# A change to a kernel

A Trainium2 kernel in raw Bass. Each change is traced through the code before it is run; then its result is given, and at the end why.

## The inputs

From the reference program:

~~~python
kernel_name = 'mk_decoder_preln_d1_seqx_r4_7b4e37'
~~~

The reference program's inputs, by name, type and shape:

~~~text
x: float32 [2, 512, 1024]
ctx_4096: float32 [2, 1024, 1024]
L0_attn_Wq: float32 [1024, 4096]
L0_attn_Wk: float32 [1024, 1024]
L0_attn_Wv: float32 [1024, 1024]
L0_attn_Wo: float32 [4096, 1024]
L0_xattn_x1_scale: float32 [1]
L0_xattn_x1_zp: float32 [1]
L0_xattn_x2_scale: float32 [1]
L0_xattn_x2_zp: float32 [1]
L0_ffn_A_w: float32 [512, 1024]
L0_ffn_B_w: float32 [1024, 512]
L0_ffn_Wq_w: float32 [16, 1024]
L0_ffn_keys: float32 [64, 16]
~~~

## The kernel

This version passes the check below. Parts that the changes do not touch are left out, as marked.

~~~python
from contextlib import ExitStack
import numpy as np
import concourse.bass as bass
from concourse import mybir
BACC = {"dynamic_dma_scratch_size": 2048}
P = 128
ALU = mybir.AluOpType
ACT = mybir.ActivationFunctionType
F32 = mybir.dt.float32
F32R = mybir.dt.float32r
BF16 = mybir.dt.bfloat16
HEAD = 128
# ... lines 13 to 49 left out
UNITS = 64
HALVES = 16
SEQ = ("P1", "P6", "P2", "P7", "P5", "P4", "P3")
NARROW_HEADS = ([("q", h) for h in range(4, 16, 2)] + [("k", 4)] + [("q", h) for h in range(16, 26, 2)] + [("k", 6)]
                + [("q", h) for h in range(26, 32, 2)])
NARROW = len(NARROW_HEADS)
JOBS = 7 * NARROW
PLACES = [(1, 1)] + [(u, p) for u in range(2, UNITS)
                     for p in ((0, 1, 2) if u in (3, 5, 8, 12, 16) else (0,) if u in (50, 52, 55) else (0, 1))]
JOB_AT = {pl: j for j, pl in enumerate(PLACES[:JOBS])}
JOB_UNIT = [u for u, p in PLACES[:JOBS]]
LAST_JOB_UNIT = JOB_UNIT[-1]
SHORT = [u for u in range(2, LAST_JOB_UNIT + 1) if (u, 1) not in JOB_AT]
# ... lines 63 to 65 left out
PAIRS = 8
FIRST_STEPS = 2 * PAIRS
STEP_AT = {(u, p): 2 * n + p for n, u in enumerate(range(UNITS + 1 - PAIRS, UNITS + 1)) for p in (0, 1)}
# ... lines 69 to 71 left out
def build(nc, x, ctx_in, Wq, Wk, Wv, Wo, x1s, x1z, x2s, x2z, A_w, B_w, Wr, keys, cos_in, sin_in, out):
# ... lines 73 to 76 left out
    H = S
# ... lines 78 to 86 left out
    with ExitStack() as whole:
        sb, _ = hold(whole)
        ident = sb("ident", [P, P], F32)
        late = sb("late", [P, 2, P], BF16)
        identb, one = late[:, 0, :], late[:, 1, :]
        pair_kept = late[:].rearrange("p n c -> p (n c)").bitcast(F32)
# ... lines 93 to 103 left out
        o_dram = {n: nc.dram_tensor(f"o_{n}", [2 * PAIRS, P, H], F32, kind="Internal").ap()
# ... lines 105 to 112 left out
        with ExitStack() as second:
# ... lines 114 to 128 left out
            n_u = sb2("n_u", [P, 2, H], F32)
# ... lines 130 to 141 left out
            narrow = (nraw, ((hi_a, hi_b), (lo_a, lo_b)), n_u, n_turn, n_sin, n_ta, n_p1)
        with ExitStack() as third:
# ... lines 144 to 146 left out
            w00 = sb3("w00", [P, 2 * PAIRS, H], F32)
# ... lines 148 to 150 left out
            oa = [sb3(f"oa_{n}", [P, 2, 2, H], F32R) for n in ("hi", "lo")]
            p1 = sb3("p1", [P, TPB, H], F32)
            ob = [sb3(f"ob_{n}", [P, 2, 2, H], F32R) for n in ("hi", "lo")]
            oraw = sb3("oraw", [P, 2, 2, H], F32)
            outp = (w00, w11, w10, w01, oa, p1, ob, oraw)
# ... lines 156 to 159 left out
        with ExitStack() as es:
# ... lines 161 to 171 left out
            with ExitStack() as sems:
                attention(nc, hold(es), sems, x_t, Wq, Wk, Wv, Wo, cos_in, sin_in, (x1s, x1z, x2s, x2z),
                          ctx_in.rearrange("b k n -> (b k) n"), qk_dram, v_dram, o_dram, A_w, B_w, pair_kept, proj, heads,
# ... lines 175 to 216 left out
def attention(nc, held, es, x_t, Wq, Wk, Wv, Wo, cos_in, sin_in, quant_in, ctx_rows, qk_dram, v_dram, o_dram,
# ... lines 218 to 225 left out
    nraw, nrings, n_u, n_turn, n_sin, n_ta, n_p1 = narrow
    w00, w11, w10, w01, oa, p1, ob, oraw = outp
# ... lines 228 to 259 left out
    job_done, job_p1, job_read, turn_made = sem("job_done"), sem("job_p1"), sem("job_read"), sem("turn_made")
# ... lines 261 to 263 left out
    o_in = [sem(f"o_in{n}") for n in range(2)]
    fa_hi, fb_hi, fa_lo, fb_lo = sem("fa_hi"), sem("fb_hi"), sem("fa_lo"), sem("fb_lo")
    first_done, first_read = sem("first_done"), sem("first_read")
    oa_hi, ob_hi, oa_lo, ob_lo = sem("oa_hi"), sem("ob_hi"), sem("oa_lo"), sem("ob_lo")
    step_done, out_read, wt_first, wt_sum = sem("step_done"), sem("out_read"), sem("wt_first"), sem("wt_sum")
    Z2, R2 = scal[:, 3:4], calc[:, 1:2]
    def as32(ap):
        return ap.bitcast(F32)
# ... lines 272 to 315 left out
    def jobs_of(u):
        return [JOB_AT[u, p] for p in (0, 1, 2) if (u, p) in JOB_AT]
# ... lines 318 to 322 left out
    def turning_job(u):
        return 7 * panel_of("q", 4 * (u // 8) + u % 4) + 5 + batch_of(u) if u >= 8 else None
    def steps_of(u):
        return [STEP_AT[u, p] for p in (0, 1) if (u, p) in STEP_AT]
    def job_bank(j):
        return banks[:, 6 + j % 2, :]
# ... lines 329 to 338 left out
    def made_half(b, i):
        return (n_u[:, 1, :] if i else n_sin[:]) if b else n_turn[:, i, :]
# ... lines 341 to 347 left out
        k = 4 * (u // 8) + u % 4
        return k // (2 * PAIRS), k % (2 * PAIRS)
    def o_names(u):
        return O_STORES[batch_of(u), o_place(u)[0]]
    def o_count(u):
        return 16 * sum(len(o_names(v)) for v in range(u % 2, u + 1, 2))
    def score_tile(i):
        s, c = SCORE_AT[i]
        return score[:, s, c:c + P * (i + 1)]
    def step_bank(m, t):
        return banks[:, 4 * (m % 2) + t, :]
    def step_banks(m, tp):
        return banks[:, 4 * (m % 2) + 2 * tp:4 * (m % 2) + 2 * tp + 2, :]
    def w01_pair(q):
# ... lines 362 to 367 stand in the diff
    block = es.enter_context(nc.Block())
    @block.sync
    def _(sp):
        def load_w(s, names):
            W, col = (Wk, 0) if s == 0 else (Wq, 0) if s in TURNED else (Wv, s // 2)
            for name in names:
                f0 = col * 512 + int(name[1]) * 256
                k0 = int(name[2]) * 512
                sp.dma_start(quarter(s, name).rearrange("p (k c) -> p k c", k=KH),
                             W[k0:k0 + 512, f0:f0 + 256].rearrange("(k p) c -> p k c", p=P)
                             ).then_inc(w_in[s % 2][QUARTER[name]], 16)
        def store(s, c, fb):
            n = tile_no(s, c, fb)
            i, j = int(c[1]), int(c[2])
# ... lines 382 to 400 left out
        def load_q(u):
            if u >= 2:
                sp.wait_ge(q_lo, u - 1)
            if u >= 8:
                sp.wait_ge(q_kept[batch_of(u)], 64 * (panel_of("q", 4 * (u // 8) + u % 4) + 1))
            sp.dma_start(q_raw[:, u % 2, :], qk_dram[GROUPS + 4 * (u // 8) + u % 4, batch_of(u)]
                         ).then_inc(q_in[u % 2], 16)
# ... lines 408 to 415 left out
        def keep_turned(j):
# ... lines 417 to 420 left out
            sp.wait_ge(turn_made, 2 * e + b + 1)
# ... lines 422 to 425 left out
        def keep_out(u):
# ... lines 427 to 429 left out
            for name in o_names(u):
                sp.dma_start(o_dram[name][o_place(u)[1]], o_st[u % 2][:]).then_inc(o_kept[u % 2], 16)
# ... lines 432 to 436 left out
        def load_wo_early(n):
            which, q = WO_PIECES[n]
            if q == 0:
                sp.wait_ge(job_done, JOBS - (4, 1, 3, 0)[which])
            if which == 0:
                load_wo(w00, 0, 0, w00_in[q // 4], q)
            elif which == 1:
                load_wo(w10, 2 * PAIRS, 0, w10_in[q // 4], q)
            elif which == 2:
                load_wo(w11, 2 * PAIRS, 1, w_in[q // 4][q % 4], q)
            else:
                load_wo(w01, 0, 1, w01_in[q // 4], q)
        def load_first(f):
            if f == 0:
# ... lines 451 to 461 stand in the diff
            m, q = s // PAIRS, s % PAIRS
            if s < 2:
                sp.wait_ge(fa_lo, FIRST_STEPS - 1 + s)
            else:
                sp.wait_ge(oa_lo, s - 1)
            name = {"P2": "A01", "P3": "S4", "P6": "S2", "P7": "S3", "P5": "S1", "P4": "N11"}[OUT[m]]
            if q == 0 and name[0] == "S":
                sp.wait_ge(s_added[name], 16 * {"S1": 3, "S2": 7, "S3": 4, "S4": 10}[name])
            elif q == PAIRS - 2 and name in ("S1", "S2", "S4"):
                sp.wait_ge(s_added[name], 16 * {"S1": 4, "S2": 8, "S4": 12}[name])
# ... lines 472 to 478 stand in the diff
                sp.wait_ge(c_quant, n - 1)
            sp.dma_start(raw[:, n % 2, :], ctx_rows[n * P:(n + 1) * P, :]).then_inc(ctx_in[n % 2], 16)
        for t in range(TPB):
            sp.dma_start(resid[:, t, :], x_t[t]).then_inc(x_in[t], 16)
        load_w(0, ("A00", "A01"))
        for t in range(TPB, TT):
            sp.dma_start(resid[:, t, :], x_t[t]).then_inc(x_in[t], 16)
        load_w(1, ("A00",))
        load_w(0, ("A10", "A11"))
        load_w(1, ("A01", "A10", "A11"))
        sp.dma_start(cos[:], cos_in).then_inc(tables_in, 16)
        sp.dma_start(sin[:], sin_in).then_inc(tables_in, 16)
        for n, v in enumerate(quant_in):
            sp.dma_start(scal[:, n:n + 1], v.rearrange("(a b) -> a b", a=1).to_broadcast([P, 1])).then_inc(scal_in, 16)
        for s, c in BLOCKS:
            if (s, c) == (LASTP, "C10"):
# ... lines 495 to 497 left out
                load_kv(0)
                load_q(0)
                load_q(1)
            if (s, c) == (LASTP, "C01"):
                load_q(2)
            store(s, c, 0)
            store(s, c, 1)
            if s + 2 < PANELS and c == "C10":
                sp.wait_ge(w_lo, AT[s, "P4"] + 1)
                load_w(s + 2, ("A11", "A10"))
            if s + 2 < PANELS and c == "C11":
                sp.wait_ge(w_lo, AT[s, "P3"] + 1)
                load_w(s + 2, ("A00", "A01"))
            if (s, c) == (LASTP, "C10"):
# ... lines 512 to 524 stand in the diff
                keep_turned(JOB_AT[u - 1, 0])
            if tight:
                load_q(u + 2)
            if u == LAST_JOB_UNIT + 1:
                load_first(3)
            if u % 4 == 1 and half_of(u) + 1 < HALVES:
                load_kv(half_of(u) + 1)
# ... lines 532 to 539 stand in the diff
                if (u - 1, p) in JOB_AT:
                    keep_turned(JOB_AT[u - 1, p])
            for f in steps_of(u + 1):
                if f >= 4:
                    load_first(f)
            if u > LAST_JOB_UNIT + 1:
                keep_out(u - 2)
            if u > JOB_UNIT[JOBS - 5]:
                for n in range(early, min(early + 2, EARLY)):
                    load_wo_early(n)
                early = min(early + 2, EARLY)
        load_step(0)
        load_step(1)
        keep_out(UNITS - 2)
        keep_out(UNITS - 1)
        sp.wait_ge(mix_done, UNITS)
        for n in range(early, EARLY):
            load_wo_early(n)
        for s in range(2, STEPS):
# ... lines 559 to 563 left out
            if s == 4 * PAIRS - 4:
                sp.wait_ge(o_kept[0], o_count(UNITS - 2))
# ... lines 566 to 581 left out
    def _(pool):
        link = Links(pool, pool_link)
# ... lines 584 to 589 left out
        def w_low(n):
            s, p = ORDER[n]
            pool.wait_ge(w_hi, n + 1)
            nc.gpsimd.tensor_tensor(wring[:, 1, n % 3, :], factor(s, p), as32(wring[:, 0, n % 3, :]),
# ... lines 594 to 617 left out
        def k_low(h):
            pool.wait_ge(kv_hi, 2 * h + 1)
            nc.gpsimd.tensor_tensor(kT[1][:, h % 2, :], kv_raw[:, 0, :], as32(kT[0][:, h % 2, :]),
                                    ALU.subtract).then_inc(kv_lo, 1)
        def v_low(h):
            pool.wait_ge(kv_hi, 2 * h + 2)
            nc.gpsimd.tensor_tensor(vv[1][:, h % 2, :, :], kv_raw[:, 1, :].rearrange("p (j c) -> p j c", c=HEAD),
                                    as32(vv[0][:, h % 2, :, :]), ALU.subtract).then_inc(kv_lo, 1)
        def q_low(u):
            pool.wait_ge(q_hi, u + 1)
            nc.gpsimd.tensor_tensor(qh[1][:, u % 2, :], q_raw[:, u % 2, :], as32(qh[0][:, u % 2, :]),
                                    ALU.subtract).then_inc(q_lo, 1)
        def narrow_low(j):
            pool.wait_ge(n_hi, j + 1)
            nc.gpsimd.tensor_tensor(split(n_ring(1, j)), n_factor(j), split(as32(n_ring(0, j))), ALU.subtract
# ... lines 633 to 653 left out
        def turn_added(j):
# ... lines 655 to 657 left out
            pool.wait_ge(job_read, 6 * e + j % 7)
            x, y = made_half(b, 0), made_half(b, 1)
            if b:
                nc.gpsimd.tensor_tensor(x, q_made[:, 1, :], x, ALU.subtract)
                nc.gpsimd.tensor_tensor(y, y, q_made[:, 0, :], ALU.add).then_inc(turn_made, 1)
            else:
                nc.gpsimd.tensor_tensor(x, x, q_made[:, 0, :], ALU.subtract)
                nc.gpsimd.tensor_tensor(y, q_made[:, 1, :], y, ALU.add).then_inc(turn_made, 1)
        def accumulate(name, source, g, before):
# ... lines 667 to 669 left out
            nc.gpsimd.dma_start(out=o_dram[name][k:k + 4].rearrange("k p c -> (k p) c"),
                                in_=o_dram[source][k:k + 4].rearrange("k p c -> (k p) c"),
                                accum_op=ALU.add, max_dma_last_dim=8192).then_inc(s_added[name], 16)
        def accumulate_negated(g, n):
            if n == 0:
                for v in (8 * g + 6, 8 * g + 7):
                    pool.wait_ge(o_kept[v % 2], o_count(v))
            if g < 4:
                accumulate(("S4", "S2", "S3")[n], "S1", g, g)
            else:
                accumulate(("S4", "S2", "S1")[n], "N11", g, (4 + 2 * (g - 4) + 1, g, g - 4)[n])
        def accumulate_plain(g):
            for n in (8 * g + 2, 8 * g + 3):
                pool.wait_ge(o_kept[n % 2], o_count(n))
# ... lines 684 to 690 stand in the diff
        w_low(1)
        w_low(2)
        weight_sum(0, "S1")
        w_low(3)
        pool.wait_ge(ln_out_v, 5)
        weight_sum(0, "S3")
        for t in range(TPB):
            t1(t)
        pool.wait_ge(t_sum, 2 * TPB)
        w_low(4)
        for t in range(TPB):
            t4(t)
        weight_sum(0, "S2")
        for n in range(5, len(ORDER)):
# ... lines 705 to 721 left out
        for u in range(UNITS):
            if (u - 1, 0) in JOB_AT and u - 1 < LAST_JOB_UNIT and u % 4 != 3:
                turn_added(JOB_AT[u - 1, 0])
            if u == LAST_JOB_UNIT + 1:
                first_low(1)
            if u >= 1 and u + 1 < UNITS:
# ... lines 728 to 730 left out
            for p in (1, 2):
                if (u - 1, p) in JOB_AT:
                    turn_added(JOB_AT[u - 1, p])
            for j in jobs_of(u + 1)[1:]:
                narrow_low(j)
            if u == LAST_JOB_UNIT:
                first_low(0)
                turn_added(JOBS - 1)
            elif u == LAST_JOB_UNIT + 1:
# ... lines 740 to 744 left out
            if u % 4 == 2:
                if (u, 0) in JOB_AT:
                    turn_added(JOB_AT[u, 0])
# ... lines 748 to 773 left out
    def _(act):
        link = Links(act, act_link)
# ... lines 776 to 793 left out
        def fill_high(f):
            act.wait_ge(fill_turned, f + 1)
            nc.scalar.copy(fill_place(f, 0), fill_bank(f)).then_inc(fill_hi, 1)
        def w_high(n):
# ... lines 798 to 804 left out
            nc.scalar.copy(wring[:, 0, n % 3, :], factor(s, p)).then_inc(w_hi, 1)
        def keep_p1(s, fbs=(0, 1)):
            for fb in fbs:
                act.wait_ge(p_done, done(s, "P1", fb))
                nc.scalar.copy(p1_copy(s, fb), alpha(s, fb)).then_inc(p1_read, 1)
        def k_high(h):
            act.wait_ge(kv_in, 32 * h + 32)
            nc.scalar.copy(kT[0][:, h % 2, :], kv_raw[:, 0, :]).then_inc(kv_hi, 1)
        def v_high(h):
            nc.scalar.copy(vv[0][:, h % 2, :, :], kv_raw[:, 1, :].rearrange("p (j c) -> p j c", c=HEAD)
                           ).then_inc(kv_hi, 1)
        def q_high(u):
# ... lines 817 to 819 left out
            nc.scalar.copy(qh[0][:, u % 2, :], q_raw[:, u % 2, :]).then_inc(q_hi, 1)
        def narrow_high(j):
            e, p = j // 7, SEQ[j % 7]
            if j < 2:
                act.wait_ge(p_done, done(LASTP, "P4", 1))
            elif j < 4:
                act.wait_ge(p_done, done(LASTP, "P5", 1))
            else:
                act.wait_ge(job_done, j - 3)
            if p in ("P1", "P2", "P4"):
                act.wait_ge(n_in[e % 2][int(FACTOR[p][2])], 16 * (e // 2 + 1))
            else:
                act.wait_ge(n_sum, 4 * e + SUMS[{"P6": "S2", "P7": "S3", "P5": "S1", "P3": "S4"}[p]])
            nc.scalar.copy(split(n_ring(0, j)), n_factor(j)).then_inc(n_hi, 1)
        def keep_job(j):
            if SEQ[j % 7] == "P1":
                act.wait_ge(job_done, j + 1)
# ... lines 837 to 852 stand in the diff
                nc.scalar.copy(p1[:, 2 + n, :], banks[:, 6 + n, :]).then_inc(first_read, 1)
        def step_high(s):
            m, q = s // PAIRS, s % PAIRS
            act.wait_ge(o_in[s % 2], 16 * (FIRST_STEPS // 2 + s // 2 + 1))
            if s < 2:
# ... lines 858 to 864 stand in the diff
                act.wait_ge(w_in[q // 4][q % 4], 16 * (PANELS // 2) + 16)
            elif OUT[m] == "P5":
                act.wait_ge(wt_first, q + 1)
            else:
                act.wait_ge(wt_sum, PAIRS * {"P6": 0, "P7": 1, "P4": 2}[OUT[m]] + q + 1)
            nc.scalar.copy(ob[0][:, s % 2, :, :], out_factor(m, q)).then_inc(ob_hi, 1)
        def probs_high(u):
            for c in range(3):
                act.wait_ge(turn_done, 3 * u + c + 1)
                if c == 0 and u > 0:
                    act.wait_ge(mix_done, u)
                nc.scalar.copy(pT[0][:, chunk_at(u, c):chunk_at(u, c) + CHUNK_WIDTH[c]],
                               turned_chunk(turned, mixed, c)).then_inc(pT_hi, 1)
        def exps(u):
# ... lines 879 to 940 left out
        q_high(0)
        v_high(0)
        q_high(1)
        for u in range(UNITS):
            if u > 0:
                probs_high(u - 1)
                for p in (1, 2):
                    if (u - 1, p) in JOB_AT:
                        keep_job(JOB_AT[u - 1, p])
                if u + 1 < UNITS:
                    q_high(u + 1)
            if u == LAST_JOB_UNIT + 1:
                first_high(1)
            if u not in SHORT:
# ... lines 955 to 960 stand in the diff
                    narrow_high(j)
            if u > 0:
# ... lines 963 to 969 stand in the diff
            if (u + 1, 1) in STEP_AT and u > LAST_JOB_UNIT:
                first_high(STEP_AT[u + 1, 1])
            if u % 4 == 2 and half_of(u) + 1 < HALVES:
                k_high(half_of(u) + 1)
                v_high(half_of(u) + 1)
        probs_high(UNITS - 1)
        step_high(0)
        keep_out(UNITS - 1)
        keep_second_pass()
        for s in range(1, STEPS):
            step_high(s)
            n = s - 4 * PAIRS
            if 1 <= n:
                keep_ctx(n - 1)
# ... lines 984 to 993 left out
    def _(dve):
        link = Links(dve, dve_link)
# ... lines 996 to 1008 left out
        def fill_low(f):
            dve.wait_ge(fill_hi, f + 1)
            nc.vector.tensor_tensor(fill_place(f, 1), fill_bank(f), as32(fill_place(f, 0)),
# ... lines 1012 to 1075 left out
            if s in TURNED:
                c01_sum(s, fb)
                c01_turn(s, fb)
            else:
                dve.wait_ge(p_done, done(s, "P3", fb))
                dve.wait_ge(u_read, 4 * s + fb + 1)
                slot_free(n)
                nc.vector.tensor_tensor(qst[slot_of(n)], gamma(s, fb), u_copy(s, 2, fb), ALU.add).then_inc(made, 1)
        def job_turned(b, with_sin, with_cos):
            nc.vector.tensor_tensor(with_sin, b, sin[:], ALU.mult)
            nc.vector.tensor_tensor(with_cos, b, cos[:], ALU.mult).then_inc(job_read, 1)
        def read_begun(u):
            return u in SHORT and (u - 1, 1) in JOB_AT and SEQ[JOB_AT[u - 1, 1] % 7] == "P5"
        def begin_read(j):
            e = j // 7
# ... lines 1091 to 1096 stand in the diff
                return
            dve.wait_ge(job_done, j + 1)
            dve.wait_ge(job_p1, e + 1)
            if p == "P6":
                nc.vector.tensor_tensor(n_u[:, 0, :], b, n_p1[:], ALU.add).then_inc(job_read, 1)
            elif p == "P7":
                if e:
                    dve.wait_ge(q_kept[1], 64 * e)
                nc.vector.tensor_tensor(n_u[:, 1, :], b, n_p1[:], ALU.add).then_inc(job_read, 1)
            elif p == "P2":
                if e:
                    dve.wait_ge(q_kept[0], 64 * e)
                job_turned(b, made_half(0, 1), made_half(0, 0))
            elif p == "P5":
                if not begun:
                    begin_read(j)
                link(nc.vector.tensor_tensor(b, b, n_u[:, 1, :], ALU.add))
                job_turned(b, made_half(1, 0), made_half(1, 1))
            elif p == "P4":
                if e:
                    dve.wait_ge(turn_made, 2 * e)
                else:
                    for n in (2, 3):
                        dve.wait_ge(st[n], 16 * ((TILES - 8) // 4 + 4))
# ... lines 1121 to 1129 stand in the diff
            dve.wait_ge(root_ready, h + 3)
            row_scale_out(nc, lnw, rstd, ts, link)
            link(nc.vector.tensor_scalar(scl[:, 0, ts], rstd[:, ts], calc[:, 0:1], None, ALU.mult))
            link(nc.vector.tensor_tensor(lnw[:, 2, ts], moments[:, ts, 0], scl[:, 0, ts], ALU.mult))
            nc.vector.tensor_scalar(scl[:, 1, ts], lnw[:, 2, ts], -1.0, scal[:, 1:2], ALU.mult,
                                    ALU.add).then_inc(scl_done, 1)
        def probs_low(u):
            for c in range(3):
                sl = slice(chunk_at(u, c), chunk_at(u, c) + CHUNK_WIDTH[c])
                dve.wait_ge(pT_hi, 3 * u + c + 1)
                nc.vector.tensor_tensor(pT[1][:, sl], turned_chunk(turned, mixed, c), as32(pT[0][:, sl]),
                                        ALU.subtract).then_inc(pT_lo, 1)
        def peaks(u):
            for n, i in enumerate(TILE_ORDER):
                w = P * (i + 1)
# ... lines 1145 to 1154 left out
        def normalise(u):
            dve.wait_ge(exp_done, 4 * u + 1)
            nc.vector.reciprocal(inv[:, 3:4], total[:, 3:4]).then_inc(inv_done, 1)
            if read_begun(u):
                begin_read(JOB_AT[u - 1, 1])
# ... lines 1160 to 1162 left out
            dve.wait_ge(o_copied, u)
            dve.wait_ge(mix_done, u + 1)
            link(nc.vector.tensor_copy(pair_kept, turned[:, 1, P:2 * P]))
            nc.vector.tensor_tensor(mixed[:, H - P:H], mixed[:, H - P:H], pair_kept, ALU.add)
            nc.vector.tensor_tensor(o_st[0][:, H - P:H], o_st[0][:, H - P:H], turned[:, 1, 0:P],
                                    ALU.subtract if batch_of(u) else ALU.add).then_inc(pair_added, 1)
        def first_weight_low(f):
            q = f % PAIRS
            dve.wait_ge(fb_hi, f + 1)
            nc.vector.tensor_tensor(ob[1][:, f % 2, :, :], w00[:, 2 * q:2 * q + 2, :], as32(ob[0][:, f % 2, :, :]),
                                    ALU.subtract).then_inc(fb_lo, 1)
        def keep_first_pass():
            dve.wait_ge(first_done, PAIRS)
            for n in range(2):
                nc.vector.tensor_copy(p1[:, n, :], banks[:, 6 + n, :]).then_inc(first_read, 1)
# ... lines 1178 to 1184 stand in the diff
                                    ALU.subtract).then_inc(ob_lo, 1)
        def wt(m, q):
            b00, b10, b11, b01 = (w00[:, 2 * q:2 * q + 2, :], w10[:, 2 * q:2 * q + 2, :], w11[:, 2 * q:2 * q + 2, :],
                                  w01_pair(q))
            if m == 0:
                dve.wait_ge(w01_in[q // 4], 64)
                nc.vector.tensor_tensor(b01, b01, b00, ALU.subtract).then_inc(wt_first, 1)
            elif m == 1:
                dve.wait_ge(wt_first, q + 1)
                nc.vector.tensor_tensor(b11, b11, b01, ALU.subtract).then_inc(wt_sum, 1)
            elif m == 2:
                dve.wait_ge(wt_sum, q + 1)
                nc.vector.tensor_tensor(b00, b11, b00, ALU.subtract).then_inc(wt_sum, 1)
            else:
# ... lines 1199 to 1316 left out
        for u in range(UNITS):
            if u > 0:
# ... lines 1319 to 1321 left out
                if u == LAST_JOB_UNIT + 3:
                    first_weight_low(STEP_AT[u, 1])
                probs_low(u - 1)
            peaks(u)
            if u == 0:
                c11(LASTP, 1)
            if u == 1:
                c01(LASTP, 1)
            if u in SHORT:
                normalise(u)
            if (u - 1, 2) in JOB_AT:
                read_job(JOB_AT[u - 1, 2])
            elif (u - 1, 1) in JOB_AT:
                read_job(JOB_AT[u - 1, 1], read_begun(u))
            if (u, 1) in STEP_AT and u != LAST_JOB_UNIT + 3:
# ... lines 1337 to 1348 stand in the diff
                keep_first_pass()
            if (u + 1, 0) in STEP_AT:
                first_weight_low(STEP_AT[u + 1, 0])
        probs_low(UNITS - 1)
        first_weight_low(FIRST_STEPS - 1)
        for s in range(STEPS):
            m, q = s // PAIRS, s % PAIRS
            step_low(s)
            if 4 <= s < 4 + PAIRS:
                wt(0, s - 4)
            if 1 <= m < 4:
                wt(m, q)
            elif m >= 4:
                quant_ctx(s - 4 * PAIRS)
# ... lines 1363 to 1382 left out
    def _(pe):
# ... lines 1384 to 1507 left out
        def job(j):
# ... lines 1509 to 1512 left out
            elif i < 2:
                pe.wait_ge(job_read, 6 * (e - 1) + 5 + i)
            elif i == 2:
                pe.wait_ge(job_p1, e + 1)
            else:
                pe.wait_ge(job_read, 6 * e + i - 2)
            opens = p in ("P1", "P6", "P5", "P3")
            for k in range(KH):
                for n, (a, c) in enumerate(PASSES):
                    ins = nc.tensor.matmul(job_bank(j), n_ring(a, j)[:, k * P:(k + 1) * P], xc[:, XI[p], c, k, :],
                                           start=(opens and k == 0 and n == 0), stop=(k == KH - 1 and n == 2),
                                           skip_group_check=True)
            ins.then_inc(job_done, 1)
        def first_step(f):
            q = f % PAIRS
            pe.wait_ge(fa_lo, f + 1)
            pe.wait_ge(fb_lo, f + 1)
            if f == 0:
                pe.wait_ge(job_read, 6 * NARROW)
            if f == PAIRS:
                pe.wait_ge(first_read, 2)
            for k in range(2):
                for n in range(2):
                    for i, (a, c) in enumerate(PASSES):
                        ins = nc.tensor.matmul(banks[:, 6 + n, :], oa[a][:, f % 2, k, n * P:(n + 1) * P],
                                               ob[c][:, f % 2, k, :], start=(q == 0 and k == 0 and i == 0),
                                               stop=(q == PAIRS - 1 and k == 1 and i == 2), skip_group_check=True)
            ins.then_inc(first_done, 1)
        def place(u, n):
            if (u, n) in JOB_AT:
                job(JOB_AT[u, n])
            if (u, n) in STEP_AT:
                first_step(STEP_AT[u, n])
        def step(s):
# ... lines 1547 to 1549 left out
            if s == 0:
                pe.wait_ge(pT_lo, 3 * UNITS)
                pe.wait_ge(masked_done, 4 * UNITS)
            if s == PAIRS:
                pe.wait_ge(o_copied, UNITS)
# ... lines 1555 to 1557 left out
            for k in range(2):
                for t in range(TPB):
                    for i, (a, c) in enumerate(PASSES):
                        ins = nc.tensor.matmul(step_bank(m, t), oa[a][:, s % 2, k, t * P:(t + 1) * P],
                                               ob[c][:, s % 2, k, :], start=(q == 0 and k == 0 and i == 0),
# ... lines 1563 to 1585 left out
        product(0, "P5", (0,))
        fills(range(26, 28))
        product(0, "P5", (1,))
        for s, p in ORDER[5:-2]:
            product(s, p)
        product(LASTP, "P5", (0,))
        for u in range(UNITS):
            scores(u)
            if u == 0:
                product(LASTP, "P5", (1,))
                product(LASTP, "P3", (0,))
            if u == 1:
                product(LASTP, "P3", (1,))
            place(u - 1, 2)
            place(u, 0)
# ... lines 1601 to 1608 stand in the diff
            step(s)
        pe.wait_ge(out_read, 10)
        pe.wait_ge(one_made, 1)
def ln_bank(score, turned, n):
    b = score[:, n % 4, :] if n % 4 < 3 else turned[:, 0, :]
    return b.rearrange("p (k c) -> p k c", c=P)
def turned_chunk(turned, mixed, c):
    return turned[:, c, :] if c < 2 else mixed[:, 0:256]
def mix_and_experts(nc, held, es, out_t, Wr, keys, bT, resid, ident, identb, stats, moments, rstd, lnw, mean_rstd,
                    scal, calc, scl, one, raw, a_rows, b_rows, q2, ctx_pairs, q1, row_sum, banks, KT, TT, TPB, H):
    sb, sem = held
    D = KT * P
    N = EXPERTS * RANK
    NT = N // P
    NB = TT // TPB
# ... lines 1624 to 1738 left out
    def _(act):
# ... lines 1740 to 1750 left out
        def copy_turned(t):
            act.wait_ge(q_turned, t + 1)
            if t == 2:
                act.wait_ge(p_done, PB["mul", 2 * (t - 2) + 1] + 1)
            nc.scalar.copy(q1T[:, t % 2, :, :], qb).then_inc(q_copied, 1)
        def high(kind, f):
            act.wait_ge(f_turned, LB[kind, f] + 1)
            if kind == "x" and f >= 2:
                act.wait_ge(z_done, f // 2)
            if kind == "z" and f >= 1:
                act.wait_ge(p_done, PB["out", 2 * f - 1] + 1)
            if kind == "k":
                nc.scalar.copy(keysT[:], filled(kind, f)[0:ROUTER, 0, 0:EXPERTS]).then_inc(f_hi, 1)
            else:
                nc.scalar.copy(target(kind, f)[0], filled(kind, f)).then_inc(f_hi, 1)
        def read_product(t):
            for half in range(2):
                m = 2 * t + half
                act.wait_ge(p_done, PB["mul", m] + 1)
                act.wait_ge(row_done, t + 1)
                if m >= 2:
                    act.wait_ge(m_added, m - 1)
                nc.scalar.activation(part[:, half, :], pb[PB["mul", m] % 2], ACT.Identity,
                                     bias=rowterm[:, t:t + 1], scale=S12).then_inc(m_read, 1)
# ... lines 1775 to 1788 left out
            act.wait_ge(peak_done, t + 1)
            nc.scalar.activation(weight[:, 0, :], seen[:], ACT.Exp, bias=peak[:, 0:1]).then_inc(exp_done, 1)
        def highs(kind, fills):
            for f in fills:
                high(kind, f)
        column_term(0)
        column_term(1)
        copy_turned(0)
        column_term(2)
        column_term(3)
        highs("a", range(2))
        copy_turned(1)
        high("a", 2)
        scale_tile(2)
# ... lines 1803 to 1817 stand in the diff
        root(1)
        highs("b", range(2, 4))
        read_product(2)
        normalise(1)
        highs("b", range(4, 6))
        exponentials(0)
        highs("x", (2, 3))
        high("z", 0)
        root(2)
        normalise(2)
        highs("b", range(6, 8))
        read_product(3)
        scale_tile(4)
        exponentials(1)
        highs("x", (4, 5))
        read_product(4)
        root(3)
        high("z", 1)
        normalise(3)
        scale_tile(5)
        for i in range(2, TT):
# ... lines 1839 to 1842 left out
            if 2 < i < TT - AHEAD:
                read_product(i + AHEAD)
            if i > 2:
                high("z", i - 1)
# ... lines 1847 to 1855 left out
        high("z", TT - 1)
    @block.vector
    def _(dve):
        link = Links(dve, dve_link)
# ... lines 1860 to 1872 left out
        def quantise(t):
            if t >= 2:
                dve.wait_ge(v_scaled, t - 1)
            if t >= 2:
                if t - 2 < BY_PE:
                    dve.wait_ge(q_turned, t - 1)
                else:
                    dve.wait_ge(q_moved, 16 * (t - 1 - BY_PE))
            round_rows(nc, v1[:, t % 2, :], q1[:, t % 2, :], row_sum[:, t:t + 1], link).then_inc(v_quant, 1)
        def low(kind, f):
            dve.wait_ge(f_hi, LB[kind, f] + 1)
            if kind == "k":
                dve.wait_ge(f_lo, LB[kind, f])
                dve.sem_inc(f_lo, 1)
                return
            h, l = target(kind, f)
            nc.vector.tensor_tensor(l, filled(kind, f), h.bitcast(F32), ALU.subtract).then_inc(f_lo, 1)
        def row_term(t):
            if t >= 1:
                dve.wait_ge(v_quant, t)
            nc.vector.tensor_scalar(rowterm[:, t:t + 1], row_sum[:, t:t + 1], ROW, None, ALU.mult).then_inc(row_done, 1)
# ... lines 1894 to 1899 left out
        def product_stats(t):
            dve.wait_ge(m_added, 2 * t + 2)
            row_stats(nc, resid, stats, moments, t, link)
            row_scale_in(nc, moments, lnw, slice(t, t + 1), var3)
# ... lines 1904 to 1930 left out
            ins.then_inc(z_gated, 1)
        def add_out(t, half):
            sl = slice(half * 512, half * 512 + 512)
            n = PB["out", 2 * t + half]
            dve.wait_ge(p_done, n + 1)
            nc.vector.tensor_tensor(resid[:, t, sl], pb[n % 2], resid[:, t, sl], ALU.add).then_inc(o_added, 1)
        def lows(kind, fills):
            for f in fills:
                low(kind, f)
        for n in (1, 0):
            ts = slice(TPB + 2 * n, TPB + 2 * n + 2)
            nc.vector.tensor_tensor(resid[:, ts, 0:512], resid[:, ts, 0:512], banks[:, 4 + 2 * n:6 + 2 * n, :],
                                    ALU.subtract).then_inc(last_read, 1)
        quantise(1)
# ... lines 1945 to 1958 stand in the diff
                                ALU.subtract).then_inc(mT_lo, 1)
        lows("a", range(6, 8))
        lows("x", range(2))
        late_stats(TPB + 1)
        add_product(1)
        product_stats(1)
        row_term(2)
        lows("b", range(2))
        scale_of(1)
        quantise(3)
        lows("b", range(2, 4))
        add_product(2)
        lows("b", range(4, 6))
        gate(0)
        lows("x", (2, 3))
        product_stats(2)
        low("z", 0)
        scale_of(2)
        row_term(3)
# ... lines 1978 to 1980 left out
        quantise(4)
        row_term(4)
# ... lines 1983 to 1986 left out
        product_stats(3)
# ... lines 1988 to 1990 left out
        low("z", 1)
        for i in range(2, TT):
            if 2 < i < TT - AHEAD:
                add_product(i + AHEAD)
            if i > 2:
                low("z", i - 1)
            if i == 3:
                late_scale(1)
            if i + AHEAD < TT:
                product_stats(i + AHEAD)
            if i + 3 < TT:
                quantise(i + 3)
                row_term(i + 3)
# ... lines 2004 to 2012 left out
        low("z", TT - 1)
# ... lines 2014 to 2016 left out
    def _(pe):
# ... lines 2018 to 2023 left out
        def turn_fill(kind, f):
            b = filled(kind, f)
            if kind == "a" and f < 2:
                pe.wait_ge(last_read, 2)
            if kind == "z":
                if f == 0:
                    pe.wait_ge(q_copied, BY_PE)
            elif IN_LB[kind, f] >= 3:
                pe.wait_ge(f_lo, LB[in_lb[IN_LB[kind, f] - 3]] + 1)
            if kind == "x":
                if f % 2 == 0:
                    pe.wait_ge(n_done, f // 2 + 1)
                blocks = [(b[:, k, :], norm[:, (4 * (f % 2) + k) * P:(4 * (f % 2) + k + 1) * P]) for k in range(4)]
            elif kind == "a":
                blocks = [(b[:, k, :], a_rows[:, f // 2, (4 * (f % 2) + k) * P:(4 * (f % 2) + k + 1) * P])
                          for k in range(4)]
            elif kind == "b":
                blocks = [(b[:, j, :], b_rows[:, f, j * P:(j + 1) * P]) for j in range(NT)]
            elif kind == "k":
                pe.wait_ge(k_in, 16)
                blocks = [(b[0:ROUTER, 0, 0:EXPERTS], kraw[:])]
            else:
                pe.wait_ge(z_gated, f + 1)
                blocks = [(b[:, j, :], zg[:, j * P:(j + 1) * P]) for j in range(NT)]
            for dst, src in blocks:
                rows = src.shape[0]
                ins = nc.tensor.transpose(dst, src, ident[0:rows, 0:rows])
            ins.then_inc(f_turned, 1)
        def turn_quantised(t):
            if t == 0:
                pe.wait_ge(last_read, 1)
            if t >= 1:
                pe.wait_ge(v_quant, t)
                pe.wait_ge(q_copied, t)
            for k in range(KT):
                ins = nc.tensor.transpose(qb[:, k, :], q1[:, t % 2, k * P:(k + 1) * P], identb[:])
            ins.then_inc(q_turned, 1)
# ... lines 2061 to 2125 left out
        def turn_fills(kind, fills):
            for f in fills:
                turn_fill(kind, f)
        def column_sum(n):
            for k in range(KT // 2):
                ins = nc.tensor.matmul(banks[:, n, :], one[:],
                                       ctx_pairs[:, (n // 2) * (KT // 2) + k, (n % 2) * 512:(n % 2) * 512 + 512],
                                       start=(k == 0), stop=(k == KT // 2 - 1))
            ins.then_inc(sum_done, 1)
        column_sum(0)
        column_sum(1)
        turn_quantised(0)
        column_sum(2)
        column_sum(3)
        turn_fills("a", range(2))
        turn_quantised(1)
        turn_fill("a", 2)
# ... lines 2143 to 2154 stand in the diff
                multiply(i + AHEAD)
            if i == 0:
                turn_fills("b", range(2))
            if i >= 1:
                turn_fill("z", i - 1)
            hidden(i, range(0, KT // 2))
            if i == 0:
                turn_fills("b", range(2, 4))
            if i == 1:
                turn_fills("b", range(6, 8))
            hidden(i, range(KT // 2, KT))
            if i == 0:
                turn_fills("b", range(4, 6))
            if i + 1 < TT:
                turn_fills("x", (2 * i + 2, 2 * i + 3))
# ... lines 2170 to 2173 left out
        turn_fill("z", TT - 1)
# ... lines 2175 to 2198 left out
~~~

## The check

Each version is built for the chip and then run in the instruction-level simulator with its race detector on. The run must end, and the outputs must be finite and agree with the reference within bounds. A version can fail by a data race, a semaphore race, a deadlock, NaN or inf, wrong values, a read of memory that it has not written, or a refusal by the build. The simulator fills memory that was never written with NaN and refuses most reads of bytes that still belong to an earlier tile.

## Change 1, to the kernel above

~~~diff
--- before.py
+++ after.py
@@ -362,6 +362,10 @@
         return w01[:, 2 * q:2 * q + 2, :]
     def w_pair(m, q):
         return {"P2": w10, "P3": w11, "P6": w11, "P7": w00, "P4": w10}[OUT[m]][:, 2 * q:2 * q + 2, :]
+    def first_rows(f):
+        return oraw[:, 0, :, (f % 2) * 256:(f % 2) * 256 + 256]
+    def step_rows(s):
+        return oraw[:, (s + 1) % 2, :, :]
     def out_factor(m, q):
         return w01_pair(q) if OUT[m] == "P5" else w_pair(m, q)
     STEPS = PAIRS * len(OUT)
@@ -451,11 +455,11 @@
                 for n in (26, 27):
                     sp.wait_ge(o_kept[n % 2], o_count(n))
             if f < 2:
-                sp.wait_ge(job_read, 6 * NARROW - 1 + f)
+                sp.wait_ge(job_read, 6 * NARROW - 1)
             if f >= 2:
                 sp.wait_ge(fa_lo, f - 1)
             q, half = f % PAIRS, f // PAIRS
-            sp.dma_start(oraw[:, f % 2, :, 0:256],
+            sp.dma_start(first_rows(f),
                          o_dram["A00"][2 * q:2 * q + 2, :, half * 256:half * 256 + 256].rearrange("k p c -> p k c")
                          ).then_inc(o_in[f % 2], 16)
         def load_step(s):
@@ -472,7 +476,7 @@
             elif q == 0:
                 for n in ((58, 59) if name == "A01" else (62, 63)):
                     sp.wait_ge(o_kept[n % 2], o_count(n))
-            sp.dma_start(oraw[:, s % 2, :, :], o_dram[name][2 * q:2 * q + 2].rearrange("k p c -> p k c")
+            sp.dma_start(step_rows(s), o_dram[name][2 * q:2 * q + 2].rearrange("k p c -> p k c")
                          ).then_inc(o_in[s % 2], 16)
         def load_ctx(n):
             if n >= 2:
@@ -512,13 +516,17 @@
                 sp.wait_ge(w_lo, len(ORDER))
                 load_narrow(0)
                 load_narrow(1)
+        def whole_early(v):
+            return 4 <= v < 8 or 8 <= v < UNITS and (v - 4, 0) in JOB_AT and turning_job(v) <= JOB_AT[v - 4, 0]
         early = 0
         for u in range(1, UNITS):
-            tight = u + 2 < UNITS and (u - 1, 0) in JOB_AT and JOB_AT[u - 1, 0] == turning_job(u + 2)
-            if u + 2 < UNITS and not tight:
+            late = u + 2 < UNITS and not whole_early(u + 2)
+            tight = late and (u - 1, 0) in JOB_AT and JOB_AT[u - 1, 0] == turning_job(u + 2)
+            if late and not tight:
                 load_q(u + 2)
             if u == LAST_JOB_UNIT:
                 load_first(0)
+                load_first(1)
             if u == LAST_JOB_UNIT + 1:
                 load_first(2)
             if (u - 1, 0) in JOB_AT:
@@ -532,8 +540,8 @@
             for j in jobs_of(u):
                 if j % 7 == 6 and j // 7 + 2 < NARROW:
                     load_narrow(j // 7 + 2)
-            if u == LAST_JOB_UNIT:
-                load_first(1)
+            if whole_early(u + 3):
+                load_q(u + 3)
             if 2 <= u <= LAST_JOB_UNIT + 1:
                 keep_out(u - 2)
             for p in (1, 2):
@@ -684,7 +692,7 @@
             accumulate("S4", "A01", g, 4 + 2 * (g - 4))
         def first_low(f):
             pool.wait_ge(fa_hi, f + 1)
-            nc.gpsimd.tensor_tensor(oa[1][:, f % 2, :, 0:256], oraw[:, f % 2, :, 0:256],
+            nc.gpsimd.tensor_tensor(oa[1][:, f % 2, :, 0:256], first_rows(f),
                                     as32(oa[0][:, f % 2, :, 0:256]), ALU.subtract).then_inc(fa_lo, 1)
         pool.wait_ge(ln_out_v, 3)
         w_low(0)
@@ -837,16 +845,19 @@
                 nc.scalar.copy(n_p1[:], job_bank(j)).then_inc(job_p1, 1)
         def first_high(f):
             q = f % PAIRS
-            act.wait_ge(o_in[f % 2], 16 * (f // 2 + 1))
             if f == 0:
                 act.wait_ge(job_done, JOBS)
             if f == 1:
                 act.wait_ge(q_kept[0], 64 * NARROW)
             if f >= 2:
                 act.wait_ge(first_done, f - 1)
-            nc.scalar.copy(oa[0][:, f % 2, :, 0:256], oraw[:, f % 2, :, 0:256]).then_inc(fa_hi, 1)
             act.wait_ge(w00_in[q // 4], 64)
-            nc.scalar.copy(ob[0][:, f % 2, :, :], w00[:, 2 * q:2 * q + 2, :]).then_inc(fb_hi, 1)
+            if f == 0:
+                nc.scalar.copy(ob[0][:, f % 2, :, :], w00[:, 2 * q:2 * q + 2, :]).then_inc(fb_hi, 1)
+            act.wait_ge(o_in[f % 2], 16 * (f // 2 + 1))
+            nc.scalar.copy(oa[0][:, f % 2, :, 0:256], first_rows(f)).then_inc(fa_hi, 1)
+            if f:
+                nc.scalar.copy(ob[0][:, f % 2, :, :], w00[:, 2 * q:2 * q + 2, :]).then_inc(fb_hi, 1)
         def keep_second_pass():
             act.wait_ge(first_done, FIRST_STEPS)
             for n in range(2):
@@ -858,7 +869,7 @@
                 act.wait_ge(first_done, FIRST_STEPS - 1 + s)
             else:
                 act.wait_ge(step_done, s - 1)
-            nc.scalar.copy(oa[0][:, s % 2, :, :], oraw[:, s % 2, :, :]).then_inc(oa_hi, 1)
+            nc.scalar.copy(oa[0][:, s % 2, :, :], step_rows(s)).then_inc(oa_hi, 1)
             if m == 0:
                 act.wait_ge(w10_in[q // 4], 64)
             elif m == 1:
@@ -955,6 +966,8 @@
                 for j in jobs_of(u + 1)[:1]:
                     narrow_high(j)
             exps(u)
+            if u == UNITS - 1:
+                first_high(STEP_AT[UNITS, 0])
             normalise_wide(u)
             if u in SHORT:
                 for j in jobs_of(u + 1)[:1]:
@@ -963,7 +976,7 @@
                 keep_out(u - 1)
             for j in jobs_of(u + 1)[1:]:
                 narrow_high(j)
-            if (u + 1, 0) in STEP_AT:
+            if (u + 1, 0) in STEP_AT and u + 1 < UNITS:
                 first_high(STEP_AT[u + 1, 0])
             if (u, 0) in JOB_AT:
                 keep_job(JOB_AT[u, 0])
@@ -1091,6 +1104,12 @@
             dve.wait_ge(job_done, j + 1)
             dve.wait_ge(job_read, 6 * e + 3)
             nc.vector.tensor_tensor(n_u[:, 0, :], job_bank(j), n_u[:, 0, :], ALU.add)
+        def begin_last(j):
+            e, b = j // 7, job_bank(j)
+            dve.wait_ge(job_done, j + 1)
+            dve.wait_ge(job_read, 6 * e + 4)
+            dve.wait_ge(turn_made, 2 * e + 1)
+            link(nc.vector.tensor_tensor(b, b, n_u[:, 0, :], ALU.add))
         def read_job(j, begun=False):
             e, p, b = j // 7, SEQ[j % 7], job_bank(j)
             if p == "P1":
@@ -1121,9 +1140,8 @@
                 link(nc.vector.tensor_tensor(b, b, n_p1[:], ALU.add))
                 job_turned(b, q_made[:, 0, :], q_made[:, 1, :])
             else:
-                dve.wait_ge(job_read, 6 * e + 4)
-                dve.wait_ge(turn_made, 2 * e + 1)
-                link(nc.vector.tensor_tensor(b, b, n_u[:, 0, :], ALU.add))
+                if not begun:
+                    begin_last(j)
                 job_turned(b, q_made[:, 0, :], q_made[:, 1, :])
         def quant_rows(h):
             ts = slice(h * TPB, (h + 1) * TPB)
@@ -1178,7 +1196,7 @@
         def step_low(s):
             m, q = s // PAIRS, s % PAIRS
             dve.wait_ge(oa_hi, s + 1)
-            nc.vector.tensor_tensor(oa[1][:, s % 2, :, :], oraw[:, s % 2, :, :], as32(oa[0][:, s % 2, :, :]),
+            nc.vector.tensor_tensor(oa[1][:, s % 2, :, :], step_rows(s), as32(oa[0][:, s % 2, :, :]),
                                     ALU.subtract).then_inc(oa_lo, 1)
             dve.wait_ge(ob_hi, s + 1)
             nc.vector.tensor_tensor(ob[1][:, s % 2, :, :], out_factor(m, q), as32(ob[0][:, s % 2, :, :]),
@@ -1337,12 +1355,14 @@
                 first_weight_low(STEP_AT[u, 1])
             if u not in SHORT:
                 normalise(u)
+            if u == LAST_JOB_UNIT:
+                begin_last(JOBS - 1)
             if 0 < u <= PAIRED and u % 2 == 0:
                 add_pair(u - 1)
             if u == 0:
                 c01(LASTP, 0)
             if (u, 0) in JOB_AT:
-                read_job(JOB_AT[u, 0])
+                read_job(JOB_AT[u, 0], u == LAST_JOB_UNIT)
             if (u, 2) in JOB_AT:
                 read_job(JOB_AT[u, 1])
             if (u, 1) in STEP_AT and STEP_AT[u, 1] == PAIRS - 1:
@@ -1601,8 +1621,9 @@
             if u > 0:
                 mix(u - 1)
             place(u, 1)
+            if u == UNITS - 1:
+                place(UNITS, 0)
             turn_probs(u)
-        place(UNITS, 0)
         place(UNITS, 1)
         mix(UNITS - 1)
         for s in range(STEPS):
@@ -1803,15 +1824,15 @@
         read_product(0)
         high("a", 3)
         high("k", 0)
+        high("a", 4)
+        copy_turned(2)
         scale_tile(3)
         root(0)
+        read_product(1)
         normalise(0)
-        high("a", 4)
-        read_product(1)
         act.wait_ge(mT_done, 1)
         nc.scalar.copy(mT[0], mb.rearrange("p (k e) -> p k e", e=EXPERTS)).then_inc(mT_hi, 1)
         highs("a", range(5, 8))
-        copy_turned(2)
         highs("x", range(2))
         highs("b", range(2))
         late_root(0)
@@ -1945,14 +1966,14 @@
         row_term(0)
         late_stats(TPB)
         lows("a", range(3))
+        quantise(2)
+        row_term(1)
         add_product(0)
-        product_stats(0)
         low("a", 3)
         low("k", 0)
+        product_stats(0)
+        low("a", 4)
         scale_of(0)
-        row_term(1)
-        quantise(2)
-        low("a", 4)
         low("a", 5)
         dve.wait_ge(mT_hi, 1)
         nc.vector.tensor_tensor(mT[1], mb.rearrange("p (k e) -> p k e", e=EXPERTS), mT[0].bitcast(F32),
@@ -2143,12 +2164,11 @@
         multiply(0)
         turn_fill("a", 3)
         turn_fill("k", 0)
+        turn_fill("a", 4)
+        turn_quantised(2)
         multiply(1)
-        turn_fill("a", 4)
         router_matrix()
-        turn_fills("a", range(5, 7))
-        turn_quantised(2)
-        turn_fill("a", 7)
+        turn_fills("a", range(5, 8))
         turn_fills("x", range(2))
         for i in range(TT):
             if i + AHEAD < TT:
~~~

### Trace

1. The hunks, in order.
   - `first_rows(f)` and `step_rows(s)` are new views of `oraw` [P,2,2,512]. Both parities of the first pass sit in `oraw[:,0]`, 256 columns each. Step s uses half (s+1)%2.
   - `load_first`: f=1 now waits `job_read` 6·NARROW−1 instead of 6·NARROW, and the destination changes. `load_step`: new destination.
   - SP loop: `whole_early` moves some `load_q(v)` to iteration v−3. `load_first(1)` moves up beside `load_first(0)`.
   - Pool `first_low`: new source view.
   - ACT `first_high`: for f=0 the `ob` copy goes ahead of the `o_in` wait. `step_high`: new view. `first_high(14)` moves to just after `exps(63)`.
   - DVE: `begin_last` splits the last P3 read. `step_low`: new view.
   - PE: `place(64,0)` goes before `turn_probs(63)`.
   - Last phase: on ACT, DVE and PE, a4, turn/copy 2, `quantise(2)`, `row_term(1)` and `read_product(1)` move.

2. Constants. NARROW = 6+1+5+1+3 = 16, so JOBS = 112. Places through unit 49 number 102; unit 50 gives 103, 51 gives 105, 52 gives 106, 53 gives 108, 54 gives 110, 55 gives 111, and (56,0) is job 111. LAST_JOB_UNIT = 56, and SHORT holds 50, 52, 55, 56. Steps: (57,0)=0 ... (63,0)=12, (63,1)=13, (64,0)=14, (64,1)=15.

3. `oraw` reuse. f=0 writes columns 0:256 of `oraw[:,0]`, f=1 writes 256:512, and f=2 writes 0:256 after `fa_lo` ≥ 1. `first_low(f)` waits `fa_hi`, so `fa_lo` covers both readers. `load_step(0)` takes `oraw[:,1]`. `load_step(1)` takes `oraw[:,0]`, which f=14 and f=15 both used; its wait is `fa_lo` ≥ FIRST_STEPS−1+1 = 16, covering both. For s=2 the slot is (3)%2=1, last used by step 0, and `oa_lo` ≥ 1 covers it. Each producer and its readers use the same helper. Shapes stay [P,2,256] and [P,2,512], with partitions in dim 0.

4. `o_in` counts. `load_step(0)` adds to `o_in[0]` after `fa_lo` ≥ 15, so `first_high(14)` has passed its wait for 128; `step_high(0)` wants 16·9 = 144. This agrees.

5. Is `oraw[:,0]`, columns 256:512, free at `job_read` 95? The third group reuses the second group's bytes; the offsets are in lines left out. The old f=0 already wrote bytes 0-1023 and 2048-3071 of this half at 95. Any 2 KiB buffer lying wholly inside the half meets those ranges, so such a buffer was already dead at 95. Only a buffer that straddles an edge, or one small enough to lie between or after those ranges, could differ, and the printed lines show none. The printed code gives no conflict; this is not fully closed.

6. `first_high(0)`: its own waits ahead of the `ob[0][:,0]` write are now only `job_done` ≥ 112 and `w00_in[0]` ≥ 64. Earlier `o_in[0]` implied `job_read` ≥ 95, the P4 read of `n_p1`. PE job 111 waits `job_read` ≥ 6·15+4 = 94, so `job_done` ≥ 112 does not imply that read. A race needs `ob_hi[:,0]` to overlay `n_p1` or something else live in P4. The `oraw` wait on 95 suggests that such bytes lie under `oraw`, allocated after both `ob` buffers, but the layout is left out. Open, with no printed evidence of overlap. `first_weight_low(0)` still comes after the DVE's own P3 read.

7. `load_q` coverage. Iteration 1: `late` holds for 3, so `load_q(3)`, then `load_q(4)`. Iterations 2, 3, 4 load 5, 6, 7. v=8: `turning_job` is 5 and JOB_AT[4,0]=6, so it is early at iteration 5, after `keep_turned(6)`. Iteration 56: v=58 turns on 110 > JOB_AT[54,0]=108, so late; it equals JOB_AT[55,0], so tight, after `keep_turned(110)`. v=59: 110 ≤ 110, early, also after that call. v=60 turns on 104 ≤ 111, early at 57; 61 is late at 59. Each v is loaded once and in order. `load_q(4)` still follows `load_kv(1)`.

8. Can the earlier load hang SP? `load_q(u+3)` waits `q_lo` ≥ u+2, which is `q_low(u+1)` in Pool iteration u, after `q_high(u+1)` in ACT iteration u. Those need q u+1, already loaded, and PE work of iteration u−1; at u=17 ACT's `keep_job` of (16,2), job 35, also needs that job, which PE runs in iteration 17 after `scores(17)`. Behind the blocked load sit `keep_out(u-2)` and `keep_turned` of (u−1,1) and (u−1,2). P2 and P7 wait for a store of a job four earlier. For a job at (4,1), four later is (6,0), read in iteration 6; for (3,1) it is (5,0), read in iteration 5. Both lie beyond what `q_low(u+1)` needs. ACT's `keep_out(u-2)` needs the store of u−4, issued at iteration u−2.

9. One dependence remains. If a Pool accumulate in iteration u−1 waited `o_kept` of u−2, it would close a cycle. The calls of `accumulate_plain` and `accumulate_negated` are in lines left out, so this rests unproved either way.

10. `begin_last(111)`. At u=56 `normalise(56)` has run through SHORT. It waits `job_done` 112 (`place(56,0)`), `job_read` 94, and `turn_made` 31, from `turn_added(110)` at the top of Pool iteration 56. Could Pool need `add_pair(55)` first? It could through `o_kept` of 55, which SP issues in iteration 57, behind `keep_turned(110)`, itself waiting on `turn_made` 31; the passing order excludes that. 111%7=6 is P3, so `begun` reaches the right branch, and the add happens once. `link` covers the read after write that the Trainium skill's VectorE page warns of. Bank 7 is not rewritten until `first_step(0)` waits `job_read` 96.

11. SP at 56: `load_first(0)` and `load_first(1)` wait 95, which is P4 read in DVE iteration 55. That read needs `turn_made` 30 only, so no cycle is formed.

12. `first_high(14)` after `exps(63)`: it waits `first_done` ≥ 13, that is step 12 at `place(63,0)`, whose factors came from ACT iteration 62. `first_high(13)` was at the end of iteration 62, so the order 13, 14, 15 holds. `load_first(14)` waits `fa_lo` ≥ 13.

13. PE runs step 14 before `turn_probs(63)`. It needs `fb_lo` 15, at the end of DVE iteration 63. Before that the DVE runs `peaks`, `normalise(63)` and `first_weight_low(13)`, which need scores and exps. `probs_low(63)`, which needs `turn_probs(63)`, comes after. `fa_lo` 15 is Pool's, in a line left out. Banks 6 and 7 keep the open group, whose start was at q=0.

14. Last phase. The fill order is a0..a3, k0, a4, a5.. on PE, ACT and DVE alike. `quantise(2)` waits `v_scaled` ≥ 1 and `q_turned` ≥ 1; `scale_tile(2)` precedes ACT's `read_product(0)`. `turn_quantised(2)` waits `v_quant` ≥ 2, `q_copied` ≥ 2. `copy_turned(2)` waits PB["mul",1]+1, so `multiply(0)` has finished with slot 0 of `q1T`. `read_product(1)` needs `row_done` 2, and `row_term(1)` is now ahead.

15. Is there a cycle there? DVE reaches low a4; ACT a4 follows k0, and PE a4 needs only an earlier low. `scale_of(0)` needs `root(0)`, behind `copy_turned(2)`, which needs `quantise(2)`, done earlier. `normalise(0)` needs `scale_of(0)`, not waiting on a5. DVE low a5 then waits for ACT after the mT copy, and PE `router_matrix` comes before a5. The chain goes forward.

16. Weighing. No fault is shown by the printed lines. The riskiest new access is `load_step(1)` over both first-pass halves, closed by its `fa_lo` 16 wait. Unseen remain the layout under `ob`/`oraw` and Pool's accumulate schedule: a race would be the likeliest failure, a hang next. A pass is expected.

Verdict before the run: it passes the check (chance of passing: 72 in 100).

### Result

The version passed the check. It also gave the right result on a Trainium2 chip.

## Why change 1 passed

A near version failed with a semaphore race:

~~~text
SemaphoreRace: Activation (I-4462) waits for semaphore $198 o_in0 >= 128, which can be met by SP (I-849) (incremented it to 128) and also by SP (I-859) (incremented it to 144): on hardware the wait may pass after either.
~~~

From that version to this one:

~~~diff
--- before.py
+++ after.py
@@ -465,8 +465,6 @@
         def load_step(s):
             m, q = s // PAIRS, s % PAIRS
-            if s == 0:
-                sp.wait_ge(job_read, 6 * NARROW)
-            elif s == 1:
-                sp.wait_ge(fa_lo, FIRST_STEPS)
+            if s < 2:
+                sp.wait_ge(fa_lo, FIRST_STEPS - 1 + s)
             else:
                 sp.wait_ge(oa_lo, s - 1)
~~~

The delicate place is `o_in[0]`, shared by both passes. Loads f=0,2,...,14 are eight increments, so `first_high(14)` waits for 16·8 = 128. `load_step(0)` is the ninth, to 144, which `step_high(0)` wants.

The line that keeps them apart is `sp.wait_ge(fa_lo, FIRST_STEPS - 1 + s)`: for s=0 SP waits for 15. The fifteenth `fa_lo` comes from `first_low(14)`, which waits `fa_hi` ≥ 15. ACT gives that only after its 128 wait has passed, so 144 cannot be reached earlier.

The near version waited `job_read` ≥ 96 instead. That frees the bytes of `step_rows(0)`, `oraw[:,1]`, which the first pass no longer uses, but it says nothing about ACT's progress. SP could then issue the ninth load behind the eighth with the wait still pending and the eighth not yet landed. The message names this pair: I-849 to 128 and I-859 to 144, waited on by I-4462. It states the rule: the wait may pass after either. The Trainium skill's DMA page gives the hardware ground: with two DMAs in flight on one semaphore, the later one's engine completions can fill the count before the earlier has landed.

The bytes are also safe: `load_step(1)` overwrites both first-pass strips only after `fa_lo` 16.

The trace in hindsight. Step 4 decided it: it ties `fa_lo` 15 to the passed wait for 128, exactly what the near version lacked. Step 16 ranks `load_step(1)` first, though the demonstrated risk is `load_step(0)`.

Step 11 is false in "needs `turn_made` 30 only": `read_job(110)` first waits `job_done` ≥ 111 and `job_p1` ≥ 16. Its conclusion stands.

Steps 5, 6 and 9 left layout and the Pool accumulates open, in lines left out. The pass settles that the checker found no such race or hang. Step 8's place for `q_low(u+1)` and step 13's Pool part also rested on unseen lines. Step 10's "the passing order excludes that" holds without the Pool lines: had Pool waited for `o_kept` of 55 before `turn_added(110)`, SP would have stood at `keep_turned(110)`, ahead of `keep_out(55)`, and the version before the change would have hung as well.

To carry over. When a load's buffer becomes free sooner, check its completion semaphore as well as its bytes: the next increment must be ordered after the consumer's pending wait on the previous count, or after the increments which that wait counts.
